# A change to a kernel

A Trainium2 kernel in raw Bass. Each change is traced through the code before it is run; then its result is given, and at the end why.

## The inputs

From the reference program:

~~~python
kernel_name = 'mk_conv_attn_hybrid_d4_conv_nhwc128_c0e06e'
~~~

The reference program's inputs, by name, type and shape:

~~~text
x: float32 [4, 64, 64, 128]
L0_conv_w_qkv: float32 [128, 384]
L0_conv_b_qkv: float32 [384]
L0_conv_w_dw: float32 [384, 1, 3, 3]
L0_conv_b_dw: float32 [384]
L0_conv_pconv_off_w: float32 [4, 32, 32, 3, 3]
L0_conv_w_off: float32 [4, 18, 128]
L0_conv_b_off: float32 [4, 18]
L0_conv_pconv_mask_w: float32 [32, 32, 3, 3]
L0_conv_w_mask: float32 [9, 128]
L0_conv_b_mask: float32 [9]
L0_conv_w_proj: float32 [128, 128]
L0_conv_b_proj: float32 [128]
L1_conv_w_qkv: float32 [128, 384]
L1_conv_w_out: float32 [128, 128]
L1_conv_b_out: float32 [128]
L1_conv_ln_scale: float32 [128]
L2_attn_Wq: float32 [128, 128]
L2_attn_bq: float32 [128]
L2_attn_Wk: float32 [128, 128]
L2_attn_bk: float32 [128]
L2_attn_Wv: float32 [128, 128]
L2_attn_bv: float32 [128]
L2_ffn_gate_w: float32 [64, 128]
L2_ffn_gate_b: float32 [64]
L2_ffn_weight1: float32 [64, 129, 512]
L2_ffn_weight2: float32 [64, 513, 128]
L3_attn_W: float32 [384, 128]
L3_attn_b: float32 [384]
L3_ffn_sigma: float32 [16]
L3_ffn_phi: float32 [4096, 16]
L3_ffn_M_u: float32 [4, 3, 128, 128]
L3_ffn_M_phi_plus: float32 [4, 16, 128, 128]
L3_ffn_M_phi_minus: float32 [4, 16, 128, 128]
L3_ffn_log_weights: float32 [4]
L3_ffn_gumbel: float32 [4]
~~~

## The kernel

This version passes the check below. Parts that the changes do not touch are left out, as marked.

~~~python
from contextlib import ExitStack
import numpy as np
import concourse.bass as bass
from concourse import mybir
F32 = mybir.dt.float32
F32R = mybir.dt.float32r
U32 = mybir.dt.uint32
I32 = mybir.dt.int32
ALU = mybir.AluOpType
ACT = mybir.ActivationFunctionType
AX = mybir.AxisListType.X
P = 128
BATCH, H, W, C = 4, 64, 64, 128
N = H * W
NT = N // P
GROUPS, HC, TAPS = 4, 32, 9
# ... lines 17 to 20 left out
PH = H + 2
NG = N // 512
# ... lines 23 to 27 left out
CH = 64
# ... lines 29 to 45 left out
    def sb(self, name, shape, dt=F32):
        return self.ctx.enter_context(self.nc.sbuf_tensor(f"{self.name}_{name}", shape, dt))
    def psum(self, name, shape):
        return self.ctx.enter_context(self.nc.psum_tensor(f"{self.name}_{name}", shape, F32))
    def sem(self, name):
        self.sems.append(self.nc.alloc_semaphore(f"{self.name}_{name}"))
        return self.sems[-1]
class Chain:
    def __init__(self, eng, sem, gate, base=0):
        self.eng, self.sem, self.gate, self.base, self.n = eng, sem, gate, base, 0
    def __call__(self, instruction):
        self.n += 1
        instruction.then_inc(self.sem, 1)
        hold(self.eng, self.sem, self.base + self.n, self.gate)
def hold(eng, sem, value, gate):
    eng.wait_ge(sem, value)
    if not isinstance(value, int):
        eng.sem_inc(gate, 1)
# ... lines 64 to 69 left out
def token_norm(dve, step, gate, src, dst, stats, mv, ve, root, scratch, eps, s_var, s_std, round_):
    for t in range(NT):
        ins = dve.bn_stats(stats[:, t, :], src[:, t, :])
    step(ins)
    for t in range(NT):
        ins = dve.bn_aggr(mv[:, t, :], stats[:, t, :])
    step(ins)
    step(dve.tensor_scalar(ve, mv[:, :, 1], eps, None, ALU.add))
    dve.sem_inc(s_var, 1)
    hold(dve, s_std, round_, gate)
    inverse_root(dve, step, root, ve, scratch)
    for t in range(NT):
        ins = dve.tensor_scalar(dst[:, t, :], src[:, t, :], mv[:, t, 0:1], root[:, t:t + 1], ALU.subtract, ALU.mult)
    step(ins)
def first_layers(nc, A, x, records, meta, mid, out):
    AHEAD = 4
# ... lines 86 to 88 left out
    with ExitStack() as ctx:
        st = Stage(nc, ctx, "l01")
        area = st.sb("area", [P, AREA])
        id_s = st.sb("id", [P, P])
        gm_s = st.sb("gm", [P, P])
        ones = st.sb("ones", [1, P])
# ... lines 95 to 113 left out
        wq_s = st.sb("wq", [P, 3 * C])
# ... lines 115 to 132 left out
        done = [st.sb(f"done{i}", [P, C]) for i in range(2)]
# ... lines 134 to 137 left out
        peak = st.sb("peak", [P, GROUPS])
        total = st.sb("total", [P, GROUPS])
# ... lines 140 to 148 left out
        brow = st.sb("brow", [1, 2, C])
# ... lines 150 to 155 left out
        lst = late[:, 12 * NT:18 * NT].rearrange("p (t k) -> p t k", k=6)
        lmv = late[:, 18 * NT:20 * NT].rearrange("p (t k) -> p t k", k=2)
        lve, lrt, lsc = (late[:, (20 + i) * NT:(21 + i) * NT] for i in range(3))
        NB = 4
        ps = [st.psum(f"ps{i}", [P, 512]) for i in range(NB)]
        ps_s = st.psum("pss", [P, 512])
# ... lines 162 to 197 left out
        s_exp = st.sem("exp")
# ... lines 199 to 201 left out
        s_dve = st.sem("dve")
# ... lines 203 to 226 left out
        s_gate = st.gates()
# ... lines 228 to 242 left out
        def taken(jobs, n):
            return sum(1 for j in jobs[:n] if j[0] != "offs")
# ... lines 245 to 406 left out
        def _(pe):
# ... lines 408 to 462 left out
            def linear(b):
                pe.wait_ge(l_x, b * 96 + 96)
                pe.wait_ge(l_act, b * LJ)
                for gap in range(LG):
                    for n, (kind, g, own) in enumerate(lj):
# ... lines 468 to 497 left out
                        if kind == "qt":
# ... lines 499 to 504 left out
                            for t in range(4):
                                i = 4 * g + t
                                last = pe.transpose(bank[:, t * P:t * P + P], qv[:, i, 0, :], id_s[:, :])
                        if kind == "o":
# ... lines 509 to 513 left out
                            for t in range(4):
# ... lines 515 to 517 left out
                                last = pe.matmul(o, ones[:, :], bl_s, start=False, stop=True)
# ... lines 519 to 531 left out
        def _(act):
            def points(b):
                pj = plan(b)
                for gap in range(PG):
                    if gap == 1:
                        act.wait_ge(a_var, b + 1)
                        act.activation(sc[:, 2:3], sc[:, 4:5], ACT.Sqrt).then_inc(a_std, 1)
# ... lines 539 to 544 left out
                    for n, (kind, at, own) in enumerate(pj):
# ... lines 546 to 549 left out
                        if kind == "x":
                            ins = act.activation(a_chan[:, at * 512:at * 512 + 512], bank[:, :], ACT.Copy)
                        if kind == "qkv":
# ... lines 553 to 555 left out
                            ins = act.activation(pads[f][:, 1 + 8 * g:9 + 8 * g, 1:1 + W], bank[:, :].rearrange("p (a b) -> p a b", b=W),
                                                 ACT.Identity, bias=bn_s[:, f:f + 1])
                        if kind in ("kt", "vt"):
                            if at == 0 and kind == "kt" and b:
                                act.wait_ge(a_mst, b * 32 + 32)
                            ins = act.activation((kv_t if b else kv_t0)[:, 4 * at:4 * at + 4, :, int(kind == "vt"), :],
                                                 bank[:, :].rearrange("p (t g d) -> p t g d", g=GROUPS, d=HC), ACT.Copy)
                        if kind == "qt":
# ... lines 564 to 567 left out
                            ins = act.activation(qry[:, 4 * at:4 * at + 4, :], bank[:, :].rearrange("p (t c) -> p t c", c=C),
                                                 ACT.Copy, scale=float(HC) ** -0.5)
                        if kind == "off4":
                            ins = act.activation(conv4[:, at * 512:at * 512 + 512], bank[:, :], ACT.Copy)
                        if kind == "offm":
                            if at == 0:
                                act.wait_ge(a_qst, b * 16 + 16)
                            ins = act.activation(convm[:, at * 512:at * 512 + 512], bank[0:HC, :], ACT.Copy)
                        ins.then_inc(a_act, 1)
# ... lines 577 to 580 left out
            def linear(b):
                for gap in range(LG):
                    if gap == 1:
                        act.wait_ge(l_var, b + 1)
                        act.activation(sc[:, 2:3], sc[:, 4:5], ACT.Sqrt).then_inc(l_std, 1)
                        act.wait_ge(l_norm, b * 3 + 3)
                    if gap == 3:
                        act.wait_ge(l_kmax, b + 1)
                        act.activation(l_k_c, l_k_c, ACT.Exp, bias=kmax[:, :], accum_out=ksum[:, :]).then_inc(l_kexp, 1)
                    if gap == 5:
                        act.wait_ge(l_qmax, b + 1)
                        act.activation(qv[:, :, 0, :], qv[:, :, 0, :], ACT.Exp).then_inc(l_qexp, 1)
                    for n, (kind, g, own) in enumerate(lj):
# ... lines 594 to 597 left out
                        if kind in ("x", "qt"):
                            ins = act.activation(l_chan[:, g * 512:g * 512 + 512], bank, ACT.Copy)
                        if kind == "k":
                            ins = act.activation(l_k_c[:, g * 512:g * 512 + 512], bank, ACT.Identity, bias=bcol[:, :])
                        if kind == "qv":
                            ins = act.activation(qv[:, 2 * g:2 * g + 2, :, :].rearrange("p t f d -> p (t f d)"), bank, ACT.Copy)
                        if kind in ("kt", "o"):
# ... lines 605 to 607 left out
                            ins = act.activation(k_t[:, 4 * g:4 * g + 4, :].rearrange("p t d -> p (t d)"), bank, ACT.Copy)
                        ins.then_inc(l_act, 1)
                    if gap == 8:
                        act.wait_ge(l_lvar, b + 1)
                        act.activation(lrt, lve, ACT.Sqrt).then_inc(l_lstd, 1)
                    yield
            def query(t):
                s, two = t % AHEAD, t % 2
                act.wait_ge(s_row[s], 16 * (t // AHEAD + 1))
                act.activation(ps_q[two], row[s][:, QUERY:META], ACT.Copy).then_inc(s_query, 1)
# ... lines 618 to 620 left out
            for t in range(TILES):
                act.wait_ge(s_dve, t * STEPS + SCORED)
                act.activation(prob[:, :], score[:, :], ACT.Exp).then_inc(s_exp, 1)
                act.wait_ge(s_att, t + 1)
                act.activation(att_c[:, :], ps_a, ACT.Copy).then_inc(s_attc, 1)
                if t + 1 < TILES:
                    query(t + 1)
                act.wait_ge(s_dve, (t + 1) * STEPS)
                act.dma_start(mid[t // NT, t % NT * P:t % NT * P + P, :], done[t % 2][:, :]).then_inc(s_done[t % 2], 16)
# ... lines 630 to 634 left out
        def _(dve):
# ... lines 636 to 639 left out
            def spread(sums, values, chain, act_sem, act_base, stat, gsum, var, std, nm, norm, pair, mean, cell, source):
                for g in range(NG):
                    dve.wait_ge(act_sem, act_base + g + 1)
                    ins = dve.bn_stats(sums[:, g, :], values[:, g * 512:g * 512 + 512])
# ... lines 644 to 673 left out
            def points(b):
# ... lines 675 to 678 left out
                dve.tensor_scalar(wn_s[:, :], wq_s[:, :], sc[:, 2:3], None, ALU.mult).then_inc(a_norm, 1)
                for pad in pads:
# ... lines 681 to 683 left out
                    ins = dve.memset(pad[:, 1:1 + H, PH - 1], 0.0)
                step_a(ins)
                dve.wait_ge(a_bias, b + 1)
                dve.tensor_tensor(bn_s[:, :], ps_s[:, 2:5], bq_s[:, :], ALU.add).then_inc(a_norm, 1)
                yield
                dve.wait_ge(a_act, b * PA + taken(plan(b), after(plan(b), "qkv")))
# ... lines 690 to 708 left out
                def shifts(g):
                    n = after(pj, "offs") - NG + g
                    dve.wait_ge(a_job, b * PJ + n + 1)
                    dve.tensor_tensor(off[:, 4 * g:4 * g + 4, :], ps[n % NB][:, :].rearrange("p (t k) -> p t k", k=P)[:, :, 0:OFFS],
                                      bo_s[:, :].unsqueeze(1).broadcast_to([P, 4, OFFS]), ALU.add).then_inc(a_offs, 1)
# ... lines 714 to 718 left out
                dve.wait_ge(a_offs, b * NG + NG)
# ... lines 720 to 745 left out
                for i, part in enumerate((upper, lower)):
                    step_a(dve.tensor_tensor(wgt[:, :, :, 2 * i + 1], part, px, ALU.mult))
                    step_a(dve.tensor_tensor(wgt[:, :, :, 2 * i], part, wgt[:, :, :, 2 * i + 1], ALU.subtract))
                dve.sem_inc(a_meta, 1)
                yield
                for g in range(NG if b else 0):
                    filtered(f=2, g=g, dst=img[2])
                    if g == NG - 1:
# ... lines 754 to 758 left out
            def linear(b):
# ... lines 760 to 763 left out
                dve.tensor_copy(bcol[:, :], ps_s[:, 2:3]).then_inc(l_norm, 1)
                dve.tensor_copy(brow[:, :, :], ps_s[0:1, 128:512].rearrange("p (f d) -> p f d", f=3)[:, 0:3:2, :]).then_inc(l_norm, 1)
                yield
                dve.wait_ge(l_act, b * LJ + FIRST["qv"])
                step_l(dve.tensor_reduce(kmax[:, :], l_k_c, AX, ALU.max))
# ... lines 769 to 779 left out
                step_l(dve.tensor_reduce(hm, q, AX, ALU.max))
                step_l(dve.tensor_tensor(q, q, hm.unsqueeze(3).broadcast_to(per), ALU.subtract))
                dve.sem_inc(l_qmax, 1)
                dve.wait_ge(l_qexp, b + 1)
                step_l(dve.tensor_reduce(hs, q, AX, ALU.add))
                step_l(dve.reciprocal(hsum, hsum))
                step_l(dve.tensor_scalar(hsum, hsum, float(HC) ** -0.5, None, ALU.mult))
                step_l(dve.tensor_tensor(q, q, hs.unsqueeze(3).broadcast_to(per), ALU.mult))
# ... lines 788 to 792 left out
                for h in range(4):
                    r = slice(HC * h, HC * h + HC)
                    ins = dve.tensor_copy(blocks[r, r], ps_c[r, r])
                step_l(ins)
                dve.sem_inc(l_blk, 1)
                dve.wait_ge(l_mix, b + 1)
                dve.tensor_scalar(mix, ps_c[:, P:2 * P], ksum[:, :], 1.0 / N, ALU.mult, ALU.mult).then_inc(l_mixc, 1)
                yield
                dve.wait_ge(l_act, b * LJ + LJ)
                token_norm(dve, step_l, s_gate[2], k_t, fin, lst, lmv, lve, lrt, lsc, 1e-5, l_lvar, l_lstd, b + 1)
                yield
                step_l(dve.tensor_copy(ls_p, ls_s))
                step_l(dve.tensor_tensor(fin, fin, ls_p.unsqueeze(1).broadcast_to([P, NT, C]), ALU.mult))
                step_l(dve.tensor_tensor(fin, fin, l_tok, ALU.add))
                dve.sem_inc(l_fin, 1)
                yield
                yield
            whole(points(0))
            side = sides(points, linear)
            for t in range(TILES):
                s, two = t % AHEAD, t % 2
                step = Chain(dve, s_dve, s_gate[2], t * STEPS)
                view = rec[two][:, :, :].rearrange("p (g k) (c d) -> p g (k c) d", k=TAPS, c=CORNERS)
                asked = ps_q[two].rearrange("p (g o d) -> p g o d", o=1, d=HC)
                keys, values = view[:, :, :, 0:HC], view[:, :, :, HC:2 * HC]
                wgt = row[s][:, GT:QUERY]
                flat = dots[:, :, :].rearrange("p k c -> p (k c)")
                sg = score[:, :].rearrange("p (g k) -> p g k", k=TAPS)
                pg = prob[:, :].rearrange("p (g k) -> p g k", k=TAPS)
                dve.wait_ge(s_query, t + 1)
                dve.wait_ge(s_rec[two], 16 * GT * (t // 2 + 1))
                step(dve.tensor_tensor(keys, keys, asked.broadcast_to([P, GROUPS, TAPS * CORNERS, HC]), ALU.mult))
                step(dve.tensor_reduce(flat, rec[two][:, :, :].rearrange("p k (c d) -> p (k c) d", c=CORNERS)[:, :, 0:HC], AX, ALU.add))
                step(dve.tensor_tensor(flat, flat, wgt, ALU.mult))
                step(dve.tensor_reduce(score[:, :], dots[:, :, :], AX, ALU.add))
                step(dve.tensor_reduce(peak[:, :], sg, AX, ALU.max))
                step(dve.tensor_tensor(sg, sg, peak[:, :].unsqueeze(2).broadcast_to([P, GROUPS, TAPS]), ALU.subtract))
                assert step.n == SCORED
                dve.wait_ge(s_exp, t + 1)
                step(dve.tensor_reduce(total[:, :], pg, AX, ALU.add))
                step(dve.reciprocal(total[:, :], total[:, :]))
                step(dve.tensor_tensor(pg, pg, total[:, :].unsqueeze(2).broadcast_to([P, GROUPS, TAPS]), ALU.mult))
                step(dve.tensor_tensor(ps_w.rearrange("p (k c) -> p k c", c=CORNERS), wgt.rearrange("p (k c) -> p k c", c=CORNERS),
                                       prob[:, :].unsqueeze(2).broadcast_to([P, GT, CORNERS]), ALU.mult))
                step(dve.tensor_tensor(values, values, ps_w.rearrange("p (g m) -> p g m", g=GROUPS).unsqueeze(3).broadcast_to(
                    [P, GROUPS, TAPS * CORNERS, HC]), ALU.mult))
                step(dve.tensor_reduce(att_t[:, :].rearrange("p (g d) -> p g d", g=GROUPS), values.rearrange("p g m d -> p g d m"),
                                       AX, ALU.add))
                assert step.n == SUMMED
                dve.wait_ge(s_proj, t + 1)
                if t >= 2:
                    dve.wait_ge(s_done[two], 16 * (t // 2))
                dve.wait_ge(s_res[two], 16 * (t // 2 + 1))
                step(dve.tensor_tensor(done[two][:, :], ps_p, res[two][:, :], ALU.add))
                assert step.n == STEPS
                next(side)
            whole(linear(BATCH - 1))
EXPERTS, HIDDEN = 64, 512
HCH = HIDDEN // P
# ... lines 852 to 861 stand in the diff
        wv_s = st.sb("wv", [P, C])
        b3_s = st.sb("b3", [P, 3])
        gw_s = st.sb("gw", [P, EXPERTS])
        gb_s = st.sb("gb", [P, 1])
        ones = st.sb("ones", [1, P])
        part = st.sb("part", [P, NG])
        kv = st.sb("kv", [P, 1])
# ... lines 869 to 875 stand in the diff
        total = st.sb("total", [P, 1])
        lst = st.sb("lst", [P, NT, 6])
        lmv = st.sb("lmv", [P, NT, 2])
        lve = st.sb("lve", [P, NT])
        lrt = st.sb("lrt", [P, NT])
# ... lines 881 to 886 stand in the diff
        s_job = st.sem("job")
        s_act = st.sem("act")
# ... lines 889 to 895 stand in the diff
        s_peak = st.sem("peak")
        s_exp = st.sem("exp")
        s_pick = st.sem("pick")
        s_pool = st.sem("pool")
# ... lines 900 to 917 stand in the diff
        @block.sync
        def _(sp):
            for dst, src in ((id_s, ident), (wq_s, wq_t), (wk_s, wk), (wv_s, wv), (gw_s, gate_t)):
                sp.dma_start(dst[:, :], src).then_inc(s_const, 16)
            for i, src in enumerate((bq, bk, bv)):
                sp.dma_start(b3_s[:, i:i + 1], src).then_inc(s_const, 16)
            for h in range(2):
                sp.dma_start(gb_s[EXPERTS * h:EXPERTS * h + EXPERTS, :], gate_b).then_inc(s_const, 16)
            for b in range(BATCH):
                for r in (slice(0, P // 2), slice(P // 2, P)):
                    sp.dma_start(toks[r, b, :, :], tiles(x, b)[r, :, :]).then_inc(s_x[b], 16)
            sp.wait_ge(s_pooled, BATCH)
        @block.tensor
# ... lines 931 to 1074 stand in the diff
        QUADS = EXPERTS // 4
        RING = 4
        w1_s = [st.sb(f"w1{i}", [P, 4, HIDDEN]) for i in range(RING)]
        w2_s = [st.sb(f"w2{i}", [P, 4, HCH, C]) for i in range(RING)]
        b1_s = st.sb("b1", [EXPERTS, HIDDEN])
        b2_s = st.sb("b2", [EXPERTS, C])
        pool_s = st.sb("pool", [P, EXPERTS, 32])
        sel = st.sb("sel", [EXPERTS, EXPERTS, 32])
        act_h = [st.sb(f"act_h{i}", [P, HCH, P]) for i in range(2)]
        act_t = [st.sb(f"act_t{i}", [P, HCH, P]) for i in range(2)]
        res_q = st.sb("res_q", [P, QUADS, C])
        res = st.sb("res", [P, BATCH, C])
        id_s = st.sb("id", [P, P])
        ps_h = [st.psum(f"psh{i}", [P, 512]) for i in range(2)]
        ps_t = [st.psum(f"pst{i}", [P, 512]) for i in range(2)]
        ps_o = [st.psum(f"pso{i}", [P, C]) for i in range(2)]
        ps = ps_h + ps_t
        s_const = st.sem("const")
        s_zero = st.sem("zero")
        s_pad = st.sem("pad")
        s_w1 = [st.sem(f"w1{i}") for i in range(RING)]
        s_w2 = [st.sem(f"w2{i}") for i in range(RING)]
        s_h = st.sem("h")
        s_gelu = st.sem("gelu")
        s_t = st.sem("t")
        s_tc = st.sem("tc")
        s_o = st.sem("o")
        s_oc = st.sem("oc")
        s_res = st.sem("res")
        s_job = st.sem("job")
        s_add = st.sem("add")
        s_out = st.sem("out")
        JOBS = NT // 2
        block = ctx.enter_context(nc.Block())
        def tiles(dram, b):
            return dram[b, :, :].rearrange("(t p) c -> p t c", p=P)
        @block.sync
        def _(sp):
            sp.dma_start(id_s[:, :], ident).then_inc(s_const, 16)
            sp.dma_start(b1_s[:, :], b1).then_inc(s_const, 16)
            sp.dma_start(b2_s[:, :], b2).then_inc(s_const, 16)
            for q in range(QUADS):
                r = q % RING
                if q >= RING:
                    sp.wait_ge(s_h, q - RING + 1)
# ... lines 1120 to 1124 left out
            for b in range(BATCH):
# ... lines 1126 to 1128 left out
                for j in range(4):
                    r = EXPERTS * (b % 2) + j
                    sp.dma_start(res[r:r + EXPERTS - 3:4, b, :], res_q[32 * j + b:32 * j + b + 1, :, :]).then_inc(s_res, 16)
            for pair in range(BATCH // 2):
                for part in range(4):
                    sp.wait_ge(s_add, pair * JOBS + (part + 1) * JOBS // 4)
                    t = slice(part * NT // 4, part * NT // 4 + NT // 4)
                    for h in range(2):
                        sp.dma_start(tiles(out, 2 * pair + h)[:, t, :], toks[:, 2 * pair + h, t, :]).then_inc(s_out, 16)
            sp.wait_ge(s_out, 16 * 4 * BATCH)
        @block.tensor
        def _(pe):
            pe.wait_ge(s_const, 48)
            pe.wait_ge(s_pad, 3)
            def hidden(q):
# ... lines 1144 to 1149 left out
                for j in range(4):
                    mm = pe.matmul(ps_h[q % 2][32 * j:32 * j + 32, :], pool_s[:, 4 * q + j, :], w1_s[r][:, j, :],
                                   start=False, stop=True, tile_position=(0, 32 * j))
                mm.then_inc(s_h, 1)
            def turn(q):
# ... lines 1155 to 1157 left out
                for k in range(HCH):
                    mm = pe.transpose(ps_t[q % 2][:, k * P:k * P + P], act_h[q % 2][:, k, :], id_s[:, :])
                mm.then_inc(s_t, 1)
            def answer(q):
# ... lines 1162 to 1168 left out
                for k in range(HCH):
                    for j in range(4):
                        mm = pe.matmul(ps_o[q % 2][32 * j:32 * j + 32, :], act_t[q % 2][:, k, 32 * j:32 * j + 32], w2_s[r][:, j, k, :],
                                       start=False, stop=k == HCH - 1, tile_position=(0, 32 * j))
                mm.then_inc(s_o, 1)
# ... lines 1174 to 1181 left out
            for pair in range(BATCH // 2):
                for g in range(JOBS):
# ... lines 1184 to 1186 left out
                    for t in range(2):
                        i = 2 * g + t
                        mm = pe.matmul(ps[n % 4][:, t * 2 * C:t * 2 * C + 2 * C], pick[:, pair, i * P:i * P + P],
                                       res[:, 2 * pair:2 * pair + 2, :].rearrange("p b c -> p (b c)"), start=True, stop=True)
                    mm.then_inc(s_job, 1)
# ... lines 1192 to 1203 left out
        def _(dve):
            dve.memset(pool_s[:, :, :], 0.0).then_inc(s_pad, 1)
            dve.wait_ge(s_pad, 1)
            dve.tensor_copy(pool_s[:, :, 0:BATCH], pooled[:, :, :].rearrange("p b e -> p e b")).then_inc(s_pad, 1)
            dve.wait_ge(s_const, 48)
            dve.tensor_copy(sel[:, :, :], id_s[0:EXPERTS, 0:EXPERTS].unsqueeze(2).broadcast_to([EXPERTS, EXPERTS, 32])).then_inc(s_pad, 1)
            def copy(q):
# ... lines 1211 to 1213 left out
                dve.tensor_copy(act_t[q % 2][:, :, :].rearrange("p k m -> p (k m)"), ps_t[q % 2][:, :]).then_inc(s_tc, 1)
# ... lines 1215 to 1222 left out
            for pair in range(BATCH // 2):
                for g in range(JOBS):
                    n = pair * JOBS + g
                    dve.wait_ge(s_job, n + 1)
                    sums = toks[:, 2 * pair:2 * pair + 2, 2 * g:2 * g + 2, :]
                    dve.tensor_tensor(sums, sums, ps[n % 4][:, :].rearrange("p (t b c) -> p b t c", t=2, b=2), ALU.add).then_inc(s_add, 1)
def choose_candidate(nc, log_weights, gumbel, sigma, m_plus, m_minus, m_u, tile_in, chunk_in, mats, mats_u, tile_mask, chunk_mask):
    with ExitStack() as ctx:
        st = Stage(nc, ctx, "l3c")
# ... lines 1232 to 1237 left out
        peak = st.sb("peak", [P, 1])
        total = st.sb("total", [P, 1])
# ... lines 1240 to 1247 left out
        s_exp = st.sem("exp")
        s_root = st.sem("root")
        s_dve = st.sem("dve")
        s_end = st.sem("end")
        gate = st.gates()[0]
        block = ctx.enter_context(nc.Block())
        @block.sync
        def _(sp):
            for dst, src in ((z, bcast(log_weights, P)), (gu, bcast(gumbel, P)), (sg, bcast(sigma, P)), (cin, chunk_in)):
                sp.dma_start(dst[:, :], src).then_inc(s_in, 16)
# ... lines 1258 to 1264 left out
        def _(act):
            act.wait_ge(s_z, 1)
            act.activation(soft[:, :], z[:, :], ACT.Exp, bias=peak[:, :], accum_out=total[:, :]).then_inc(s_exp, 1)
            for _ in range(2):
                act.activation(sg[:, :], sg[:, :], ACT.Sqrt).then_inc(s_root, 1)
                act.wait_ge(s_root, _ + 1)
        @block.vector
        def _(dve):
# ... lines 1273 to 1278 left out
            dve.wait_ge(s_exp, 1)
# ... lines 1280 to 1305 left out
def causal_attention_layer(nc, x, w_t, b_qk, b_v, causal, ident, tile_mask, mats_u, resid, normal):
    V1 = C + 1
    with ExitStack() as ctx:
        st = Stage(nc, ctx, "l3a")
        tok = st.sb("tok", [P, NT, C])
        unit = st.sb("unit", [P, NT, C])
        chan = st.sb("chan", [P, 2 + N])
        q_c = st.sb("q_c", [P, N])
        k_c = st.sb("k_c", [P, N])
# ... lines 1315 to 1319 left out
        scr = st.sb("scr", [P, N])
        id_s = st.sb("id", [P, P])
# ... lines 1322 to 1325 left out
        ones = st.sb("ones", [1, P])
        den = st.sb("den", [P, NT])
        lst = st.sb("lst", [P, NT, 6])
        lmv = st.sb("lmv", [P, NT, 2])
        lve = st.sb("lve", [P, NT])
        lrt = st.sb("lrt", [P, NT])
        lsc = st.sb("lsc", [P, NT])
        ps = [st.psum(f"ps{i}", [P, 512]) for i in range(8)]
        s_const = st.sem("const")
        s_zero = st.sem("zero")
        s_x = st.sem("x")
        s_job = st.sem("job")
        s_act = st.sem("act")
        s_v = st.sem("v")
        s_var = st.sem("var")
        s_std = st.sem("std")
        s_unit = st.sem("unit")
        s_low = st.sem("low")
        s_exp = st.sem("exp")
# ... lines 1345 to 1348 left out
        s_dve = st.sem("dve")
        s_gate = st.gates()
        PB = 3
        jobs = [("u", g, "act") for g in range(NG)] + [("q", g, "act") for g in range(NG)] + [("k", g, "act") for g in range(NG)]
# ... lines 1353 to 1355 left out
        NJ, NB = len(jobs), len(ps)
        NA = sum(j[2] == "act" for j in jobs)
        ND = NJ - NA
        def taken(n):
            return sum(j[2] == "act" for j in jobs[:n + 1]), sum(j[2] == "dve" for j in jobs[:n + 1])
        FIRST = {kind: min(n for n, j in enumerate(jobs) if j[0] == kind) for kind, *_ in jobs}
        LAST = {kind: max(n for n, j in enumerate(jobs) if j[0] == kind) for kind, *_ in jobs}
        DVE_STEPS = 81
# ... lines 1364 to 1369 left out
        def _(sp):
            for dst, src in ((id_s, ident), (cs_s, causal), (bqk, b_qk), (bv_s, b_v)):
                sp.dma_start(dst[:, :], src).then_inc(s_const, 16)
            sp.dma_start(w_s[:, :, :], w_t.rearrange("c (f d) -> c f d", d=C)).then_inc(s_const, 16)
            sp.sem_inc(s_unitout, 1)
            def load(b):
                for r in HALVES:
                    sp.dma_start(tok[r, :, :], tiles(x, b)[r, :, :]).then_inc(s_x, 16)
            def store_resid(b):
                hold(sp, s_res, b + 1, s_gate[0])
                for r in HALVES:
                    sp.dma_start(tiles(resid, b)[r, :, :], tok[r, :, :]).then_inc(s_out, 16)
            def store_unit(b):
                hold(sp, s_unit, b * 2 + 2, s_gate[0])
                for r in HALVES:
                    sp.dma_start(tiles(normal, b)[r, :, :], unit[r, :, :]).then_inc(s_unitout, 16)
# ... lines 1386 to 1547 left out
        st = Stage(nc, ctx, "l3t")
# ... lines 1549 to 1554 left out
        ps = [st.psum(f"ps{i}", [P, 512]) for i in range(8)]
        s_const = st.sem("const")
        s_in = [st.sem(f"in{i}") for i in range(2)]
        s_job = st.sem("job")
        s_act = st.sem("act")
        s_dve = st.sem("dve")
# ... lines 1561 to 1563 left out
        s_gate = st.gates()
# ... lines 1565 to 1624 left out
        st = Stage(nc, ctx, "l3p")
# ... lines 1626 to 1640 left out
        id_s = st.sb("id", [P, P])
        lag = st.sb("lag", [P, 8, FILTERS])
        ps = [st.psum(f"ps{i}", [P, 2, 512]) for i in range(3)]
# ... lines 1644 to 1651 left out
        s_x = [st.sem(f"x{i}") for i in range(2)]
# ... lines 1653 to 1668 left out
        s_gate = st.gates()
# ... lines 1670 to 1920 left out
        st = Stage(nc, ctx, "l3r")
        yin = [st.sb(f"yin{i}", [P, CH * C]) for i in range(2)]
        tok = [st.sb(f"tok{i}", [CH, CH * C]) for i in range(2)]
        dy = st.sb("dy", [P, CH])
        ps = [st.psum(f"ps{i}", [P, 512]) for i in range(4)]
        s_const = st.sem("const")
        s_in = [st.sem(f"in{i}") for i in range(2)]
        s_job = st.sem("job")
        s_add = st.sem("add")
        s_out = [st.sem(f"out{i}") for i in range(2)]
        s_gate = st.gates()
# ... lines 1932 to 1989 left out
    zero, one = np.zeros(CH + 1), np.ones(CH + 1)
# ... lines 1991 to 2003 left out
    first, last = slice(0, CH // 2), slice(CH // 2, CH)
# ... lines 2005 to 2011 left out
    turned = np.stack([-into[..., 1], into[..., 0]], -1)
# ... lines 2013 to 2032 left out
def layers01(nc, x, mid, out, A):
    records = [nc.dram_tensor(f"records{b}", (1, GROUPS, TH, TH, CORNERS, 2 * HC), F32).ap() for b in range(BATCH)]
# ... lines 2035 to 2049 left out
        st = Stage(nc, ctx, "l2")
        pooled = st.sb("pooled", [P, BATCH, EXPERTS])
        toks = st.sb("toks", [P, BATCH, NT, C])
        picks = st.sb("picks", [P, BATCH // 2, N])
# ... lines 2054 to 2066 left out
    normal = nc.dram_tensor("l3_normal", (BATCH, N, C), F32).ap()
# ... lines 2068 to 2072 left out
        st = Stage(nc, ctx, "l3")
# ... lines 2074 to 2102 left out
~~~

## The check

Each version is built for the chip and then run in the instruction-level simulator with its race detector on. The run must end, and the outputs must be finite and agree with the reference within bounds. A version can fail by a data race, a semaphore race, a deadlock, NaN or inf, wrong values, a read of memory that it has not written, or a refusal by the build. The simulator fills memory that was never written with NaN and refuses most reads of bytes that still belong to an earlier tile.

## Change 1, to the kernel above

~~~diff
--- before.py
+++ after.py
@@ -852,10 +852,11 @@
 def gate_layer(nc, x, wq_t, wk, wv, bq, bk, bv, gate_t, gate_b, ident, toks, picks, pooled):
     with ExitStack() as ctx:
         st = Stage(nc, ctx, "l2a")
+        fresh = st.sb("fresh", [P, NT, C])
         unit = st.sb("unit", [P, 2, NT, C])
-        chan = st.sb("chan", [P, N])
+        chan = [st.sb(f"chan{i}", [P, N]) for i in range(2)]
         k_c = st.sb("k_c", [P, N])
-        rest = st.sb("rest", [P, N])
+        rest = fresh[:, :, :].rearrange("p t c -> p (t c)")
         id_s = st.sb("id", [P, P])
         wq_s = st.sb("wq", [P, C])
         wk_s = st.sb("wk", [P, C])
@@ -869,7 +870,7 @@
         bkv = st.sb("bkv", [P, 1])
         diag = st.sb("diag", [P, P])
         wkv = st.sb("wkv", [P, C])
-        brow = st.sb("brow", [1, C])
+        brow = st.sb("brow", [1, 4, C])
         scr = st.sb("scr", [P, 512])
         top = st.sb("top", [P, 8])
         peak = st.sb("peak", [P, 1])
@@ -881,6 +882,7 @@
         lsc = st.sb("lsc", [P, NT])
         ps = [st.psum(f"ps{i}", [P, 512]) for i in range(6)]
         ps_s = st.psum("pss", [P, 512])
+        ps_t = st.psum("pst", [P, 512])
         s_const = st.sem("const")
         s_ones = st.sem("ones")
         s_x = [st.sem(f"x{b}") for b in range(BATCH)]
@@ -889,7 +891,8 @@
         s_v = st.sem("v")
         s_var = st.sem("var")
         s_std = st.sem("std")
-        s_unit = st.sem("unit")
+        s_one = st.sem("one")
+        s_two = st.sem("two")
         s_diag = st.sem("diag")
         s_scaled = st.sem("scaled")
         s_wkv = st.sem("wkv")
@@ -900,18 +903,21 @@
         s_pooled = st.sem("pooled")
         s_dve = st.sem("dve")
         s_gate = st.gates()
-        jobs = []
-        for h in range(2):
-            jobs += [("u", h, g, "act") for g in range(NG)] + [("k", h, g, "act") for g in range(NG)]
-            jobs += [("v", h, g, "dve") for g in range(NG)] + [("o", h, g, "dve") for g in range(NG)]
-            jobs += [("u2", h, g, "act") for g in range(NG)] + [("log", h, g, "act") for g in range(NG)]
-        jobs += [("pt", 0, g, "act") for g in range(NG)]
-        NJ, NB = len(jobs), len(ps)
-        NA = sum(j[3] == "act" for j in jobs)
-        ND = NJ - NA
-        def taken(n):
-            return sum(j[3] == "act" for j in jobs[:n + 1]), sum(j[3] == "dve" for j in jobs[:n + 1])
-        DVE_STEPS = 83
+        def first(b):
+            return [(kind, b, g, who) for kind, who in (("u", "act"), ("k", "act"), ("v", "dve")) for g in range(NG)]
+        def mixed(b):
+            return [("o", b, g, "dve") for g in range(NG)]
+        def gated(b):
+            return [(kind, b, g, "act") for kind in ("u2", "log") for g in range(NG)]
+        def turned(pair):
+            return [("pt", pair, g, "act") for g in range(NG)]
+        jobs = first(0) + mixed(0) + first(1) + gated(0) + mixed(1) + first(2) + gated(1) + mixed(2)
+        jobs += first(3) + turned(0) + gated(2) + mixed(3) + gated(3) + turned(1)
+        NB = len(ps)
+        AT = {(kind, b, g): n for n, (kind, b, g, _) in enumerate(jobs)}
+        def taken(n, who):
+            return sum(j[3] == who for j in jobs[:n + 1])
+        ROUND = {key: i + 1 for i, key in enumerate((("one", 0), ("one", 1), ("two", 0), ("one", 2), ("two", 1), ("one", 3), ("two", 2), ("two", 3)))}
         block = ctx.enter_context(nc.Block())
         def tiles(dram, b):
             return dram[bass.ds(b, 1), :, :].rearrange("o (t p) c -> (o p) t c", p=P)
@@ -931,144 +937,178 @@
         def _(pe):
             pe.wait_ge(s_const, 10 * 16)
             pe.wait_ge(s_ones, 1)
-            for pair in range(BATCH // 2):
-                hold(pe, s_act, pair * NA + 1, s_gate[1])
-                hold(pe, s_v, pair * ND + 1, s_gate[1])
-                for n, (kind, h, g, _) in enumerate(jobs):
-                    bank = ps[n % NB]
-                    if n >= NB:
-                        a, d = taken(n - NB)
-                        if jobs[n - NB][3] == "act":
-                            hold(pe, s_act, pair * NA + a + 1, s_gate[1])
-                        else:
-                            hold(pe, s_v, pair * ND + d + 1, s_gate[1])
-                    if g == 0:
-                        a, d = taken(n - 1) if n else (0, 0)
-                        if kind in ("u", "u2"):
-                            hold(pe, s_unit, pair * 4 + 2 * h + (kind == "u2") + 1, s_gate[1])
-                        if kind in ("k", "log"):
-                            hold(pe, s_act, pair * NA + a + 1, s_gate[1])
-                        if kind == "o":
-                            hold(pe, s_diag, pair * 2 + h + 1, s_gate[1])
-                            pe.matmul(ps_s[:, 0:P], wq_s[:, :], diag[:, :], start=True, stop=True)
-                            pe.matmul(ps_s[0:1, P:2 * P], bkv[:, :], id_s[:, :], start=True, stop=True).then_inc(s_scaled, 1)
-                            hold(pe, s_wkv, pair * 4 + 2 * h + 2, s_gate[1])
-                        if kind == "pt":
-                            hold(pe, s_pick, pair + 1, s_gate[1])
-                    if kind in ("u", "u2"):
-                        for t in range(4):
-                            last = pe.transpose(bank[:, t * P:t * P + P], unit[:, h, 4 * g + t, :], id_s[:, :])
-                    if kind in ("k", "v"):
-                        w = wk_s if kind == "k" else wv_s
-                        last = pe.matmul(bank[:, :], w[:, :], chan[:, g * 512:g * 512 + 512], start=True, stop=True)
+            for n, (kind, b, g, _) in enumerate(jobs):
+                bank = ps[n % NB]
+                if n >= NB:
+                    who = jobs[n - NB][3]
+                    pe.wait_ge(s_act if who == "act" else s_v, taken(n - NB, who))
+                if g == 0:
+                    if kind == "u":
+                        pe.wait_ge(s_one, b + 1)
+                    if kind == "u2":
+                        pe.wait_ge(s_two, b + 1)
+                    if kind in ("k", "log"):
+                        pe.wait_ge(s_act, taken(n - 1, "act"))
                     if kind == "o":
-                        for t in range(4):
-                            i = 4 * g + t
-                            pe.matmul(bank[:, t * P:t * P + P], chan[:, i * P:i * P + P], wkv[:, :], start=True, stop=False)
-                            last = pe.matmul(bank[:, t * P:t * P + P], ones[:, :], brow[:, :], start=False, stop=True)
-                    if kind == "log":
-                        e = slice(EXPERTS * h, EXPERTS * h + EXPERTS)
-                        last = pe.matmul(bank[e, :], gw_s[:, :], chan[:, g * 512:g * 512 + 512], start=True, stop=True)
+                        pe.wait_ge(s_diag, b + 1)
+                        pe.matmul(ps_s[:, 0:P], wq_s[:, :], diag[:, :], start=True, stop=True)
+                        pe.matmul(ps_s[0:1, P:2 * P], bkv[:, :], id_s[:, :], start=True, stop=True).then_inc(s_scaled, 1)
+                        pe.wait_ge(s_wkv, 2 * b + 2)
                     if kind == "pt":
-                        for t in range(4):
-                            i = 4 * g + t
-                            last = pe.transpose(bank[:, t * P:t * P + P], picks[:, pair, i * P:i * P + P], id_s[:, :])
-                    last.then_inc(s_job, 1)
-                hold(pe, s_act, pair * NA + NA + 1, s_gate[1])
-                for h in range(2):
-                    for t in range(NT):
-                        mm = pe.matmul(ps_s[:, 256 + 64 * h:320 + 64 * h], unit[:, h, t, :], k_c[:, t * P + 64 * h:t * P + 64 * h + 64],
-                                       start=t == 0, stop=t == NT - 1)
-                    mm.then_inc(s_pool, 1)
+                        pe.wait_ge(s_pick, b + 1)
+                if kind in ("u", "u2"):
+                    for t in range(4):
+                        src = fresh[:, 4 * g + t, :] if kind == "u" else unit[:, b % 2, 4 * g + t, :]
+                        last = pe.transpose(bank[:, t * P:t * P + P], src, id_s[:, :])
+                if kind in ("k", "v"):
+                    w = wk_s if kind == "k" else wv_s
+                    last = pe.matmul(bank[:, :], w[:, :], chan[b % 2][:, g * 512:g * 512 + 512], start=True, stop=True)
+                if kind == "o":
+                    pe.matmul(bank[:, :], ones[:, :], brow[:, :, :].rearrange("p t c -> p (t c)"), start=True, stop=False)
+                    for t in range(4):
+                        i = 4 * g + t
+                        last = pe.matmul(bank[:, t * P:t * P + P], chan[b % 2][:, i * P:i * P + P], wkv[:, :], start=False, stop=t == 3)
+                if kind == "log":
+                    e = slice(EXPERTS * (b % 2), EXPERTS * (b % 2) + EXPERTS)
+                    last = pe.matmul(bank[e, :], gw_s[:, :], chan[b % 2][:, g * 512:g * 512 + 512], start=True, stop=True)
+                if kind == "pt":
+                    for t in range(4):
+                        i = 4 * g + t
+                        last = pe.transpose(bank[:, t * P:t * P + P], picks[:, b, i * P:i * P + P], id_s[:, :])
+                last.then_inc(s_job, 1)
+                if kind == "pt" and g == NG - 1:
+                    pe.wait_ge(s_act, taken(n, "act"))
+                    if b:
+                        pe.wait_ge(s_pooled, 2)
+                    for h in range(2):
+                        for t in range(NT):
+                            mm = pe.matmul(ps_t[:, 64 * h:64 * h + 64], unit[:, h, t, :], rest[:, t * P + 64 * h:t * P + 64 * h + 64],
+                                           start=t == 0, stop=t == NT - 1)
+                        mm.then_inc(s_pool, 1)
         @block.scalar
         def _(act):
-            act.sem_inc(s_act, 1)
             act.wait_ge(s_const, 10 * 16)
-            for pair in range(BATCH // 2):
-                gate = s_gate[2]
-                for n, (kind, h, g, who) in enumerate(jobs):
-                    if g == 0 and kind in ("u", "u2"):
-                        k = pair * 4 + 2 * h + (kind == "u2")
-                        hold(act, s_var, k + 1, gate)
-                        act.activation(lrt[:, :], lve[:, :], ACT.Sqrt).then_inc(s_std, 1)
-                    if kind == "pt" and g == 0:
-                        hold(act, s_peak, pair + 1, gate)
-                        act.activation(picks[:, pair, :], picks[:, pair, :], ACT.Exp, bias=peak[:, :], accum_out=total[:, :]).then_inc(s_exp, 1)
-                    if who != "act":
-                        continue
-                    hold(act, s_job, pair * NJ + n + 1, gate)
-                    bank = ps[n % NB]
-                    cols = slice(g * 512, g * 512 + 512)
-                    if kind in ("u", "u2"):
-                        ins = act.activation(chan[:, cols], bank[:, :], ACT.Copy)
-                    if kind == "k":
-                        ins = act.activation(k_c[:, cols], bank[:, :], ACT.Identity, bias=b3_s[:, 1:2])
-                    if kind == "log":
-                        e = slice(EXPERTS * h, EXPERTS * h + EXPERTS)
-                        ins = act.activation(picks[e, pair, cols], bank[e, :], ACT.Identity, bias=gb_s[e, :])
-                    if kind == "pt":
-                        ins = act.activation(k_c[:, cols], bank[:, :], ACT.Copy)
-                    ins.then_inc(s_act, 1)
+            def root(k):
+                act.wait_ge(s_var, k)
+                act.activation(lrt[:, :], lve[:, :], ACT.Sqrt).then_inc(s_std, 1)
+            def exponent(pair):
+                act.wait_ge(s_peak, pair + 1)
+                act.activation(picks[:, pair, :], picks[:, pair, :], ACT.Exp, bias=peak[:, :], accum_out=total[:, :]).then_inc(s_exp, 1)
+            root(1)
+            for n, (kind, b, g, who) in enumerate(jobs):
+                if who != "act":
+                    continue
+                if g == 0 and kind == "k" and b in (1, 2):
+                    root(ROUND["two", b - 1])
+                if g == 0 and kind == "k" and b == 3:
+                    exponent(0)
+                if g == 0 and kind == "k" and b:
+                    act.wait_ge(s_v, taken(AT["v", b - 1, NG - 1], "dve"))
+                if g == 0 and kind == "log" and b == 0:
+                    root(ROUND["one", 2])
+                if g == 0 and kind == "u2" and b >= 2:
+                    root(ROUND["two", b])
+                if g == 0 and kind == "pt" and b:
+                    act.wait_ge(s_pool, 2)
+                    exponent(b)
+                act.wait_ge(s_job, n + 1)
+                bank = ps[n % NB]
+                cols = slice(g * 512, g * 512 + 512)
+                if kind in ("u", "u2"):
+                    ins = act.activation(chan[b % 2][:, cols], bank[:, :], ACT.Copy)
+                if kind == "k":
+                    ins = act.activation(k_c[:, cols], bank[:, :], ACT.Identity, bias=b3_s[:, 1:2])
+                if kind == "log":
+                    e = slice(EXPERTS * (b % 2), EXPERTS * (b % 2) + EXPERTS)
+                    ins = act.activation(picks[e, b // 2, cols], bank[e, :], ACT.Identity, bias=gb_s[e, :])
+                if kind == "pt":
+                    ins = act.activation(rest[:, cols], bank[:, :], ACT.Copy)
+                ins.then_inc(s_act, 1)
+                if g == NG - 1 and kind == "k" and b == 0:
+                    root(ROUND["one", 1])
+                if g == NG - 1 and kind == "log" and b == 1:
+                    root(ROUND["one", 3])
         @block.vector
         def _(dve):
             dve.memset(ones[:, :], 1.0).then_inc(s_ones, 1)
-            dve.sem_inc(s_v, 1)
             dve.wait_ge(s_const, 10 * 16)
-            for pair in range(BATCH // 2):
-                gate = s_gate[3]
-                step = Chain(dve, s_dve, gate, pair * DVE_STEPS)
-                for h in range(2):
-                    first = 6 * NG * h
-                    b = pair * 2 + h
-                    tok = toks[:, b, :, :]
-                    dve.wait_ge(s_x[b], 32)
-                    if h == 0:
-                        hold(dve, s_v, pair * ND + 1, gate)
-                    token_norm(dve, step, gate, tok, unit[:, h, :, :], lst, lmv, lve[:, :], lrt[:, :], lsc[:, :], 1e-5,
-                               s_var, s_std, 2 * b + 1)
-                    dve.sem_inc(s_unit, 1)
-                    for g in range(NG):
-                        n = first + 2 * NG + g
-                        hold(dve, s_act, pair * NA + taken(n)[0] + 1, gate)
-                        hold(dve, s_job, pair * NJ + n + 1, gate)
-                        step(dve.scalar_tensor_tensor(scr[:, :], ps[n % NB][:, :], b3_s[:, 2:3], k_c[:, g * 512:g * 512 + 512],
-                                                      ALU.add, ALU.mult, accum_out=part[:, g:g + 1]))
-                        dve.sem_inc(s_v, 1)
-                    step(dve.tensor_reduce(kv[:, :], part[:, :], AX, ALU.add))
-                    step(dve.tensor_scalar(diag[:, :], id_s[:, :], kv[:, :], None, ALU.mult))
-                    step(dve.tensor_tensor(bkv[:, :], kv[:, :], b3_s[:, 0:1], ALU.mult))
-                    dve.sem_inc(s_diag, 1)
-                    hold(dve, s_scaled, b + 1, gate)
-                    dve.tensor_copy(wkv[:, :], ps_s[:, 0:P]).then_inc(s_wkv, 1)
-                    dve.tensor_copy(brow[:, :], ps_s[0:1, P:2 * P]).then_inc(s_wkv, 1)
-                    for g in range(NG):
-                        n = first + 3 * NG + g
-                        hold(dve, s_job, pair * NJ + n + 1, gate)
-                        t4 = tok[:, 4 * g:4 * g + 4, :].rearrange("p t c -> p (t c)")
-                        step(dve.tensor_tensor(t4, t4, ps[n % NB][:, :], ALU.add))
-                        dve.sem_inc(s_v, 1)
-                    token_norm(dve, step, gate, tok, unit[:, h, :, :], lst, lmv, lve[:, :], lrt[:, :], lsc[:, :], 1e-5,
-                               s_var, s_std, 2 * b + 2)
-                    dve.sem_inc(s_unit, 1)
-                n = 12 * NG
+            step = Chain(dve, s_dve, s_gate[3])
+            def normal(b, src, dst, kind, done):
+                token_norm(dve, step, s_gate[3], src, dst, lst, lmv, lve[:, :], lrt[:, :], lsc[:, :], 1e-5, s_var, s_std, ROUND[kind, b])
+                dve.sem_inc(done, 1)
+            def one(b):
+                dve.wait_ge(s_x[b], 32)
+                normal(b, toks[:, b, :, :], fresh[:, :, :], "one", s_one)
+            def two(b):
+                if b == 2:
+                    dve.wait_ge(s_pool, 2)
+                normal(b, toks[:, b, :, :], unit[:, b % 2, :, :], "two", s_two)
+            def values(b):
+                for g in range(NG):
+                    n = AT["v", b, g]
+                    dve.wait_ge(s_act, taken(n, "act"))
+                    dve.wait_ge(s_job, n + 1)
+                    step(dve.scalar_tensor_tensor(scr[:, :], ps[n % NB][:, :], b3_s[:, 2:3], k_c[:, g * 512:g * 512 + 512],
+                                                  ALU.add, ALU.mult, accum_out=part[:, g:g + 1]))
+                    dve.sem_inc(s_v, 1)
+                step(dve.tensor_reduce(kv[:, :], part[:, :], AX, ALU.add))
+                step(dve.tensor_scalar(diag[:, :], id_s[:, :], kv[:, :], None, ALU.mult))
+                step(dve.tensor_tensor(bkv[:, :], kv[:, :], b3_s[:, 0:1], ALU.mult))
+                dve.sem_inc(s_diag, 1)
+            def folded(b):
+                dve.wait_ge(s_scaled, b + 1)
+                dve.tensor_copy(wkv[:, :], ps_s[:, 0:P]).then_inc(s_wkv, 1)
+                dve.tensor_copy(brow[:, :, :], ps_s[0:1, P:2 * P].unsqueeze(1).broadcast_to([1, 4, C])).then_inc(s_wkv, 1)
+            def added(b):
+                for g in range(NG):
+                    n = AT["o", b, g]
+                    dve.wait_ge(s_job, n + 1)
+                    t4 = toks[:, b, 4 * g:4 * g + 4, :].rearrange("p t c -> p (t c)")
+                    step(dve.tensor_tensor(t4, t4, ps[n % NB][:, :], ALU.add))
+                    dve.sem_inc(s_v, 1)
+            def chosen(pair):
                 logit = picks[:, pair, :]
-                hold(dve, s_act, pair * NA + taken(n - 1)[0] + 1, gate)
+                dve.wait_ge(s_act, taken(AT["log", 2 * pair + 1, NG - 1], "act"))
                 step(dve.tensor_reduce(peak[:, :], logit, AX, ALU.max))
                 step(dve.tensor_scalar(peak[:, :], peak[:, :], -1.0, None, ALU.mult))
                 dve.sem_inc(s_peak, 1)
-                hold(dve, s_exp, pair + 1, gate)
+                dve.wait_ge(s_exp, pair + 1)
                 step(dve.max(top[:, :], logit))
-                step(dve.match_replace(rest[:, :], top[:, :], logit, 0.0))
+                dve.wait_ge(s_job, AT["u", 3, NG - 1] + 1)
+                step(dve.match_replace(rest, top[:, :], logit, 0.0))
                 step(dve.reciprocal(total[:, :], total[:, :]))
-                step(dve.tensor_tensor(logit, logit, rest[:, :], ALU.subtract))
+                step(dve.tensor_tensor(logit, logit, rest, ALU.subtract))
                 step(dve.tensor_scalar(logit, logit, total[:, :], None, ALU.mult))
                 dve.sem_inc(s_pick, 1)
+            def summed(pair):
+                dve.wait_ge(s_pool, pair * 2 + 2)
                 for h in range(2):
-                    hold(dve, s_pool, pair * 2 + 2, gate)
-                    step(dve.tensor_copy(pooled[:, bass.ds(pair * 2 + h, 1), :].rearrange("p o e -> p (o e)"),
-                                         ps_s[:, 256 + 64 * h:320 + 64 * h]))
+                    step(dve.tensor_copy(pooled[:, 2 * pair + h, :], ps_t[:, 64 * h:64 * h + 64]))
                     dve.sem_inc(s_pooled, 1)
-                assert step.n == DVE_STEPS, step.n
+            one(0)
+            values(0)
+            folded(0)
+            one(1)
+            added(0)
+            two(0)
+            values(1)
+            one(2)
+            folded(1)
+            added(1)
+            two(1)
+            values(2)
+            one(3)
+            folded(2)
+            added(2)
+            chosen(0)
+            values(3)
+            summed(0)
+            two(2)
+            folded(3)
+            added(3)
+            two(3)
+            chosen(1)
+            summed(1)
 def expert_layer(nc, toks, pick, pooled, w1, b1, w2, b2, ident, out):
     with ExitStack() as ctx:
         st = Stage(nc, ctx, "l2b")
~~~

### Trace

1. The diff by hunk.
 - Buffers: adds `fresh` [P,32,128]; `chan` becomes two [P,4096] tensors; `rest` becomes a flat view of `fresh`; `brow` becomes [1,4,128].
 - PSUM: `ps_t` is added beside six `ps` banks and `ps_s`.
 - Semaphores: `s_unit` goes, `s_one` and `s_two` come.
 - `jobs` becomes one list over four batches, with `AT`, `taken(n, who)` and `ROUND`; `DVE_STEPS` goes.
 - PE: one loop; `brow` is added by one 512-column matmul before the four `wkv` matmuls; pooling goes to `ps_t` and reads `rest`.
 - ACT: square roots and exponentials are placed by hand; `pt` copies into `rest`; the initial `sem_inc` goes, and the +1 offsets with it.
 - DVE: helper functions called in an interleaved order.

2. Space. `pooled` 1024 + `toks` 65536 + `picks` 32768 = 99328 bytes per partition. `fresh` 16384, `unit` 32768, `chan` 32768, `k_c` 16384 = 98304. The small ones: five 512-byte tensors plus `diag` and `wkv` 3584, `b3`/`gw`/`gb` 272, `brow` 2048, `scr` 2048, norm scratch 1408, the rest about 80: 9440. The sum is 207072 against about 208 KiB = 212992, which the Trainium skill's SBUF page gives as usable on trn2. About 5.8 KiB is left, so small padding fits. PSUM is 6 + 1 + 1 = 8 banks, exactly full. Lines 2054 to 2066 are left out; no printed line adds a resident tensor.

3. Job numbers, NG = 8: u0 0-7, k0 8-15, v0 16-23, o0 24-31, u1 32-39, k1 40-47, v1 48-55, u2_0 56-63, log0 64-71, o1 72-79, first(2) 80-103, u2_1 104-111, log1 112-119, o2 120-127, u3 128-135, k3 136-143, v3 144-151, pt0 152-159, gated(2) 160-175, o3 176-183, gated(3) 184-199, pt1 200-207.

4. Do the square roots pair up? DVE norms run one0, one1, two0, one2, two1, one3, two2, two3, which is `ROUND` 1 to 8. ACT runs root(1) first, 2 after k0, 3 before k1, 4 before log0, 5 before k2, 6 after log1, 7 before u2_2, 8 before u2_3. Both rise in step, so `lrt` and `lve` alternate owners through `s_var` and `s_std`.

5. Can a root block its own producer? For root(2), DVE needs values(0) and folded(0); PE reaches o0's `s_scaled` using k0 results already out. For root(3), two(0) needs added(0), and PE's o0 banks at n=30 wait for DVE job 24, which added(0) supplies after one(1). For root(4), one(2) follows values(1), whose k1 and v1 jobs precede 64. Root(5) needs added(1); PE o1 (72-79) needs log0, already copied by ACT, and folded(1). Root(6) needs one(3), after values(2), with v2 at 96-103. No cycle appears.

6. The middle: ACT stops before k3 in `exponent(0)` for `s_peak` 1. DVE reaches `chosen(0)` after added(2), whose o2 jobs precede u3. It waits log1, raises `s_peak`, then waits `s_job` 136, met by u3, which ACT processed before stopping. PE k3 banks from n=136 need jobs 130 on, also done. After `s_exp` comes `s_pick`, so pt0 at 152 runs; values(3) frees v3's banks 146-151. Roots 7 and 8 follow two(2) and two(3): two(2) needs `s_pool` 2, which PE raises after pt0, before job 160. For two(3), o3 is before 184. The last exponent waits log3 only through `chosen(1)`. The order drains.

7. Bank reuse: n=30 waits `taken(24,"dve")`; n=62 waits the ACT count through 56. Each count is of in-order increments from one engine, so a threshold names one job. Removing the initial increments and the +1 together keeps the counts consistent. Each `s_v` increment follows a step whose completion DVE waited for.

8. `fresh` reuse. one(1) overwrites after folded(0) waited `s_scaled`, raised by PE after u0; matmuls complete in program order. one(2) follows values(1), which waited v1 jobs beyond u1; one(3) follows values(2). `match_replace` into `rest` waits for job 135. ACT's pt0 writes follow PE's `s_pick` wait. `chosen(1)` follows `s_pool` 2, after PE read `rest`. All ordered.

9. `chan` reuse. o1 (72-79) reads chan[1] although u2_0 and log0 came between: those use chan[0]. o2 reads chan[0] while u2_1 and log1 use chan[1]. o3 reads chan[1] while gated(2) uses chan[0]. Each new ACT write waits a job past the last PE read. First k waits for all u copies via `taken(n - 1, "act")`; v and o rely on that earlier wait.

10. `unit`: pt0's pooling reads both halves, holding two0 and two1; two(2) waits `s_pool` 2 before overwriting, and two(3) comes later. `k_c`: ACT k1 waits `s_v` for v0's last job, likewise later. `picks[e, b // 2]`: log2 writes pair 1 while pair 0 is in use.

11. `diag`, `bkv`, `wkv`, `brow`: values(1) overwrites `diag` after folded(0)'s `s_scaled` wait. folded(1) overwrites `wkv` after `s_scaled` 2, issued behind all o0 matmuls. `ps_s` is rewritten only after PE waited `s_wkv` for the previous batch. `ps_t` for pair 1 is guarded by `s_pooled` 2.

12. Does the new o accumulation lose its bias? The first matmul writes all 512 columns with start=True, clearing and then setting the bank's bits. The next four, start=False, each add on 128 set columns, so bias + product results, each once. Only t == 3 has stop=True; the PSUM page says `last_mm` has no observable effect, and DVE reads after `s_job`. Shapes are 1x128 by 1x512, one bank. `brow` is written in full by the broadcast copy: four repeats of 128.

13. Pooling on `ps_t`: columns 0-63 finish before the second start clears bits; bits only, data stays. DVE waits `s_pool` 2 before both copies, so no write overlaps. `peak` and `total` alternate through `s_peak` and `s_exp`. SP's final wait of 4 equals two increments per pair.

14. Forecast: no fault found. The riskiest access is `rest` sharing `fresh`, closed by `dve.wait_ge(s_job, AT["u", 3, NG - 1] + 1)`. Remaining doubt is a simulator check on the unstopped quarter columns and the nearly full SBUF. A pass is expected.

Verdict before the run: it passes the check (chance of passing: 85 in 100).

### Result

The version passed the check. It also gave the right result on a Trainium2 chip.

## Why change 1 passed

A near version deadlocked:

~~~text
DeadlockException: Deadlock detected!
simulate(): machine quiescent with 42 timeline(s) still parked — deadlock:
  core 0 I-16250: parked on SemWait { wait: SyncWait { sync_type: semaphore, id: 107, ant_name: Some("l2a_act"), wait_mode: sem_ge_imm, wait_value: Some(89), wait_reg: None }, receive_overhead_ns: 29 }
  core 0 I-16844: parked on SemWait { wait: SyncWait { sync_type: semaphore, id: 109, ant_name: Some("l2a_var"), wait_mode: sem_ge_imm, wait_value: Some(7), wait_reg: None }, receive_overhead_ns: 8 }
[cut]
~~~

From that version to this one:

~~~diff
--- before.py
+++ after.py
@@ -999,14 +999,16 @@
                 if who != "act":
                     continue
+                if g == 0 and kind == "k" and b in (1, 2):
+                    root(ROUND["two", b - 1])
+                if g == 0 and kind == "k" and b == 3:
+                    exponent(0)
                 if g == 0 and kind == "k" and b:
-                    root(ROUND["two", b - 1])
                     act.wait_ge(s_v, taken(AT["v", b - 1, NG - 1], "dve"))
                 if g == 0 and kind == "log" and b == 0:
                     root(ROUND["one", 2])
-                if g == 0 and kind == "u2" and b == 3:
-                    root(ROUND["two", 3])
-                if g == 0 and kind == "pt":
-                    if b:
-                        act.wait_ge(s_pool, 2)
+                if g == 0 and kind == "u2" and b >= 2:
+                    root(ROUND["two", b])
+                if g == 0 and kind == "pt" and b:
+                    act.wait_ge(s_pool, 2)
                     exponent(b)
                 act.wait_ge(s_job, n + 1)
~~~

The schedule is easiest to break at ACT's stop before `k` of batch 3. DVE's order there is `chosen(0)`, `values(3)`, `summed(0)`, `two(2)`. `chosen(0)` waits `s_exp` 1, and `values(3)` needs the copied `k` of batch 3. This version issues `exponent(0)` there and moves root 7 to `b >= 2` of `u2`. By then ACT has issued its copies of pt0, jobs 152 to 159, so PE can raise `s_pool` to 2 for `two(2)` with nothing more from ACT.

The near version issued `root(ROUND["two", b - 1])` for b = 3 as well, so ACT waited `s_var` 7 before `k`. That is the message's `l2a_var` wait of 7. DVE could not supply it: `chosen(0)` needed `s_exp` 1, which `exponent(0)` gave only at pt0, behind `k` on ACT. `values(3)` needed `k` too. The message's `l2a_act` 89 is ACT's count through the first `k` copy of batch 3: 88 copies end with u3. It is likely PE at job 142, which needs the bank of job 136. DVE's own parked wait is cut from the message.

The rule is from the code: each engine runs its stream in order, so a wait must not stand before work that its producer needs.

The trace in hindsight. The forecast was right, and step 6 decided it: it followed ACT into `exponent(0)`, through the `s_job` 136 wait, `s_exp`, `s_pick` and pt0 to `two(2)`. Step 4 placed root 7 before u2 of batch 2.

Step 6 is false in part: "PE k3 banks from n=136 need jobs 130 on, also done". Jobs 136 to 141 need 130 to 135, which are done; jobs 142 and 143 need 136 and 137, which ACT copies only after `exponent(0)`. No cycle follows.

Step 13 is false in "DVE waits `s_pool` 2 before both copies": pair 1 waits 4.

Step 2 rested its space sum on left-out lines. The pass settles that doubt and step 14's about the unstopped columns; the chip's right result supports both.

To carry over. When job lists of several batches are interleaved and square roots or exponentials are placed by hand in one engine's stream, follow each such wait back through the other engine's call order and check that nothing needed there stands behind the wait.
